# A change to a kernel

A Trainium2 kernel in raw Bass. Each change is traced through the code before it is run; then its result is given, and at the end why.

## The inputs

From the reference program:

~~~python
kernel_name = 'mk_perceiver_d1_seqx_r8_3b9205'
~~~

The reference program's inputs, by name, type and shape:

~~~text
x: float32 [32, 64, 512]
ctx_4096: float32 [32, 128, 512]
L0_xattn_Wq_d: float32 [512, 64]
L0_xattn_W_qk: float32 [64, 512]
L0_xattn_Wkv_d: float32 [512, 32]
L0_xattn_Wv_u: float32 [32, 512]
L0_attn_Wqkv: float32 [512, 384]
L0_attn_bqkv: float32 [384]
L0_attn_Wo: float32 [128, 512]
L0_attn_bo: float32 [512]
L0_ffn_weight: float32 [512, 512]
L0_ffn_hadamard: float32 [512, 512]
~~~

## The kernel

This version passes the check below. Parts that the changes do not touch are left out, as marked.

~~~python
from contextlib import ExitStack
import numpy as np
import concourse.bass as bass
from concourse import mybir
F32 = mybir.dt.float32
BF16 = mybir.dt.bfloat16
ALU = mybir.AluOpType
ACT = mybir.ActivationFunctionType
AX = mybir.AxisListType
P = 128
B, SQ, SKV, E = 32, 64, 128, 512
PAIRS = B // 2
EC = E // P
NH, LAT = 16, 32
LQ = E // 8
D2 = E // 4
EPS = 1e-5
ROUND = 1.5 * 2.0 ** 23
QMAX, QMIN, FLOOR = 7.0, -8.0, 1e-5
LOOP = (2, 6)
def perceiver_kernel(nc, x_rows, x_cols, ctx_cols, wq_d, w_qk, wkv_d, wv_u, wqkv, bqkv, wo, bo, weight, hadamard, out):
    with ExitStack() as ctx:
        def sb(name, shape, dt=F32):
            return ctx.enter_context(nc.sbuf_tensor(name, shape, dt))
        def sem(name):
            return ctx.enter_context(nc.semaphore(name))
        wq_raw = sb("wq_raw", [P, EC, LQ])
        wq_c = sb("wq_c", [P, EC, LQ])
        wkv_s = sb("wkv_s", [P, EC, LAT])
        wqk2 = sb("wqk2", [P, E])
# ... lines 31 to 48 left out
        scale_row = sb("scale_row", [P, E])
        ident = sb("ident", [P, P])
        ident_b = sb("ident_b", [P, P], BF16)
        fold = sb("fold", [P, LAT])
        fold4 = sb("fold4", [P, 4, LAT])
        mean_w = sb("mean_w", [P, P])
        power = sb("power", [P, 1])
        xt = sb("xt", [P, 2, EC, P])
        ct = sb("ct", [P, 2, EC, 2 * SKV])
        xr = sb("xr", [P, 2, E])
        stat1 = sb("stat1", [P, 6])
        mv1 = sb("mv1", [P, 2])
        aux1 = sb("aux1", [P, 1])
        qk_scale = sb("qk_scale", [P, 1])
        lat = sb("lat", [P, P + 2 * SKV])
        q_t = sb("q_t", [P, 2, EC, SQ])
        ckv = sb("ckv", [P, 2, 2 * SKV + 2 * LAT])
        mx = sb("mx", [P, NH])
        nmx = sb("nmx", [P, NH])
        prob = sb("prob", [P, NH, SKV])
        prob_t = sb("prob_t", [P, 4, EC, P])
        sum_a = sb("sum_a", [P, NH])
        rsum = sb("rsum", [P, EC, 4])
        u_t = sb("u_t", [P, EC, P])
        xm = sb("xm", [P, NH, LAT])
        x2 = sb("x2", [P, E])
        stat2 = sb("stat2", [P, 6])
        mv2 = sb("mv2", [P, 2])
        aux2 = sb("aux2", [P, 2])
        rstd2 = sb("rstd2", [P, 1])
        x2n = sb("x2n", [P, E])
        x2b = sb("x2b", [P, E])
        x2t = sb("x2t", [P, EC, P])
        q2 = sb("q2", [P, P])
        k2 = sb("k2", [P, P])
# ... lines 84 to 88 left out
        rsum2 = sb("rsum2", [P, 1])
        p2t = sb("p2t", [P, P])
        o2t = sb("o2t", [P, P])
        x3 = sb("x3", [P, 2, E])
        stat3 = sb("stat3", [P, 6])
        mv3 = sb("mv3", [P, 2])
        aux3 = sb("aux3", [P, 1])
        rstd3 = sb("rstd3", [P, 1])
        floor3 = sb("floor3", [P, 1])
        x3t = sb("x3t", [P, EC, P])
        amax = sb("amax", [P, 1])
        step_raw = sb("step_raw", [P, 1])
        qinv = sb("qinv", [P, 1])
        qscale = sb("qscale", [P, 1])
        z = sb("z", [P, E])
        qi = sb("qi", [P, E], BF16)
        qi_t = sb("qi_t", [P, EC, P], BF16)
        prod = sb("prod", [P, E])
        res = sb("res", [P, 2, E])
        ps = ctx.enter_context(nc.psum_tensor("ps", [P, 8, 512], F32))
        B1, B2, B3, B4 = 4, 5, 6, 7
        qit_bank = ps[:, B4, :].bitcast(BF16)[:, 0:E]
        ld_w = {k: sem("ld_" + k) for k in ("wq", "wkv", "wqk", "wv", "wqkv", "b", "wo", "w", "had")}
        ld_xt = [sem(f"ld_xt{i}") for i in range(2)]
        ld_ct = [sem(f"ld_ct{i}") for i in range(2)]
        ld_xr = [sem(f"ld_xr{i}") for i in range(2)]
        res_free = [sem(f"res_free{i}") for i in range(2)]
        last_stored = sem("last_stored")
        (consts_set, ident_set, zero_wv, mean_made, wq_ready, wabs_done, wscale_done, whalf_done, neg_done,
         tern_done, ternt_made, ternt_read, fold_made, wide_done, row_made, row_read, cb_made, const_ready, bvw_done,
         hmean_made, hmean_read, had_ready, half_int, half_prod, half_res) = [sem(n) for n in (
            "consts_set", "ident_set", "zero_wv", "mean_made", "wq_ready", "wabs_done", "wscale_done", "whalf_done",
            "neg_done", "tern_done", "ternt_made", "ternt_read", "fold_made", "wide_done", "row_made", "row_read",
            "cb_made", "const_ready", "bvw_done", "hmean_made", "hmean_read", "had_ready", "half_int", "half_prod",
            "half_res")]
        made = {k: sem("made_" + k) for k in (
            "lat", "qt", "ckv", "s", "pt", "u", "xo", "x2t", "qk", "v", "s2", "p2t", "o2t", "wo", "x3t", "had", "qit", "int")}
        read = {k: sem("read_" + k) for k in (
            "lat", "qt", "ckv", "pt", "u", "xo", "x2t", "qk", "v", "p2t", "o2t", "wo", "x3t", "had", "qit", "int")}
        done = {k: sem("done_" + k) for k in (
            "stat1", "mv1", "aux1", "qk_scale", "mx", "nmx", "exp", "sum", "rsum", "xm", "stat2", "mv2", "aux2", "rstd2",
            "x2n", "x2b", "mx2", "nmx2", "exp2", "rsum2", "stat3", "mv3", "aux3", "rstd3", "floor3", "amax", "step", "qinv",
            "qi", "qscale", "res")}
        def after(eng, s, pair, per=1):
            if isinstance(pair, int) and pair < 0:
                return
            eng.wait_ge(s, (pair + 1) * per)
        def pipeline(body):
            def at(i):
                body(i, i // 2, i % 2, 0 <= i + 1 < PAIRS, 0 <= i < PAIRS, 0 <= i - 1 < PAIRS, 0 <= i - 2 < PAIRS)
            for i in range(-1, 2 * LOOP[0]):
                at(i)
            return at
        def looped(eng, body):
            at = pipeline(body)
            with eng.Fori(*LOOP) as j:
                body(j * 2, j, 0, True, True, True, True)
                body(j * 2 + 1, j, 1, True, True, True, True)
            for i in range(2 * LOOP[1], PAIRS + 2):
                at(i)
        block = ctx.enter_context(nc.Block())
        @block.sync
        def _(sp):
            def load_cols(pair, par):
                after(sp, made["lat"], pair - 2)
                sp.dma_start(xt[:, par], x_cols[bass.ds(pair, 1)].rearrange("o p c t -> (o p) c t")).then_inc(ld_xt[par], 16)
                sp.dma_start(ct[:, par], ctx_cols[bass.ds(pair, 1)].rearrange("o p c t -> (o p) c t")).then_inc(ld_ct[par], 16)
            def load_rows(pair, par):
                after(sp, read["xo"], pair - 2)
                sp.dma_start(xr[:, par], x_rows[bass.ds(pair, 1)].rearrange("o p e -> (o p) e")).then_inc(ld_xr[par], 16)
            def store(pair, par):
                after(sp, done["res"], pair)
                sp.dma_start(out[bass.ds(pair, 1)].rearrange("o p e -> (o p) e"), res[:, par]).then_inc(res_free[par], 16)
            sp.dma_start(wq_raw[:], wq_d.rearrange("(c p) n -> p c n", p=P)).then_inc(ld_w["wq"], 16)
            sp.dma_start(wkv_s[:], wkv_d.rearrange("(c p) n -> p c n", p=P)).then_inc(ld_w["wkv"], 16)
            load_cols(0, 0)
            for r in range(2):
                sp.dma_start(wqk2[64 * r:64 * r + 64, :], w_qk).then_inc(ld_w["wqk"], 16)
            load_rows(0, 0)
            load_cols(1, 1)
# ... lines 169 to 171 left out
            sp.dma_start(w_rows[:], weight.rearrange("(c p) n -> p c n", p=P)).then_inc(ld_w["w"], 16)
            sp.dma_start(wo_s[:], wo).then_inc(ld_w["wo"], 16)
            sp.wait_ge(zero_wv, 1)
            for r in range(4):
                sp.dma_start(wv_bd[32 * r:32 * r + 32, :, 32 * r:32 * r + 32],
                             wv_u.rearrange("l (c r d) -> l c r d", c=EC, r=4)[:, :, r, :]).then_inc(ld_w["wv"], 16)
            load_rows(1, 1)
            sp.dma_start(had_s[:], hadamard.rearrange("(c p) n -> p c n", p=P)).then_inc(ld_w["had"], 16)
            sp.dma_start(wqkv_s[:], wqkv.rearrange("(c p) n -> p c n", p=P)).then_inc(ld_w["wqkv"], 16)
            load_cols(2, 0)
            def body(i, k, par, front, cross, self_, quant):
                pre = isinstance(i, int)
                if not pre or 3 <= i < PAIRS + 3:
                    store(i - 3, 1 - par)
                if not pre or 0 <= i < PAIRS - 3:
                    load_cols(i + 3, 1 - par)
                if not pre or 1 <= i < PAIRS - 1:
                    load_rows(i + 1, 1 - par)
# ... lines 190 to 198 left out
        def _(pool):
            nc.gpsimd.memset(mean_w[:], 1.0 / E).then_inc(consts_set, 1)
            nc.gpsimd.memset(power[:], -0.5).then_inc(consts_set, 1)
            nc.gpsimd.memset(ident[:], 0.0).then_inc(ident_set, 1)
            nc.gpsimd.memset(ident_b[:], 0.0).then_inc(ident_set, 1)
            nc.gpsimd.memset(p2[:], 0.0).then_inc(consts_set, 1)
# ... lines 205 to 212 left out
            def hadamard_centred():
                pool.wait_ge(hmean_read, 1)
                for c in range(EC):
                    nc.gpsimd.tensor_tensor(had_s[:, c], had_s[:, c], had_mean[:], ALU.subtract).then_inc(had_ready, 1)
            def body(i, k, par, front, cross, self_, quant):
                if self_:
                    after(pool, done["aux2"], i - 1)
# ... lines 220 to 234 left out
                if self_:
                    if isinstance(i, int) and i == 1:
                        pool.wait_ge(const_ready, 1)
                    after(pool, read["wo"], i - 2)
                    nc.gpsimd.tensor_tensor(x2b[:], x2[:], const_row[:], ALU.add).then_inc(done["x2b"], 1)
                if isinstance(i, int) and i == 1:
                    hadamard_centred()
                if front:
                    after(pool, done["aux1"], i + 1)
                    nc.gpsimd.tensor_tensor(qk_scale[:], aux1[:], power[:], ALU.pow).then_inc(done["qk_scale"], 1)
                if quant and not (isinstance(i, int) and i == PAIRS + 1):
                    after(pool, read["int"], i - 2)
                    pool.wait_ge(res_free[par], k * 16)
                    nc.gpsimd.tensor_tensor(res[:, par], prod[:], x3[:, par], ALU.add).then_inc(done["res"], 1)
            looped(pool, body)
        @block.scalar
        def _(act):
            def copy(dst, src):
                return nc.scalar.activation(dst, src, ACT.Copy)
            def body(i, k, par, front, cross, self_, quant):
                def exps(h0, h1):
                    for h in range(h0, h1):
                        last = nc.scalar.activation(prob[:, h, :], ps[:, h // 4, (h % 4) * P:(h % 4) * P + P], ACT.Exp,
                                                    bias=nmx[:, h:h + 1], scale=qk_scale[:])
                    return last
                def pt_copy(r):
                    after(act, made["pt"], i * 4 + r)
                    copy(prob_t[:, r, :, :], ps[:, r, :].rearrange("p (c t) -> p c t", c=EC)).then_inc(read["pt"], 1)
                if cross:
                    after(act, done["nmx"], i * 2)
                    exps(0, 4)
                if quant:
                    after(act, made["x3t"], i - 2)
                    after(act, made["had"], i - 3)
                    copy(x3t[:], ps[:, B2, :].rearrange("p (c t) -> p c t", c=EC)).then_inc(read["x3t"], 1)
                if cross:
                    exps(4, 8).then_inc(done["exp"], 1)
                if front:
                    after(act, made["lat"], i + 1)
                    copy(lat[:], ps[:, B3, 0:P + 2 * SKV]).then_inc(read["lat"], 1)
                if cross:
                    after(act, done["nmx"], i * 2 + 1)
                    exps(8, 12)
                if self_:
                    after(act, made["x2t"], i - 1)
                    copy(x2t[:], ps[:, B2, :].rearrange("p (c t) -> p c t", c=EC)).then_inc(read["x2t"], 1)
                if cross:
                    exps(12, 16).then_inc(done["exp"], 1)
                    if isinstance(i, int) and i == 1:
                        act.wait_ge(hmean_made, 1)
                        copy(had_mean[:], ps[:, B4, :]).then_inc(hmean_read, 1)
                    pt_copy(0)
                    pt_copy(1)
                if self_:
                    after(act, made["qk"], i - 1)
                    if isinstance(i, int) and i == 1:
                        act.wait_ge(ld_w["b"], 64)
                    nc.scalar.activation(q2[:], ps[:, B1, 0:P], ACT.Identity, bias=b_qkv[:, 0:1])
                    nc.scalar.activation(k2[:], ps[:, B1, P:2 * P], ACT.Identity, bias=b_qkv[:, 1:2])\
                        .then_inc(read["qk"], 1)
                    after(act, made["v"], i - 1)
                    copy(v2[:], ps[:, B2, 0:P]).then_inc(read["v"], 1)
                if cross:
                    pt_copy(2)
                    pt_copy(3)
                if front:
                    after(act, made["qt"], i + 1)
                    copy(q_t[:], ps[:, B2, :].rearrange("p (c b q) -> p b c q", c=EC, b=2)).then_inc(read["qt"], 1)
                if self_:
                    after(act, done["nmx2"], i - 1)
                    after(act, done["rsum2"], i - 2)
                    for bb in range(2):
                        h = slice(64 * bb, 64 * bb + 64)
                        nc.scalar.activation(p2[h, h], ps[h, B3, 0:SQ], ACT.Exp, bias=nmx2[h, :], scale=float(D2) ** -0.5,
                                             accum_out=sum2[h, :]).then_inc(done["exp2"], 1)
                if front:
                    after(act, made["ckv"], i + 1)
                    copy(ckv[:, 1 - par], ps[:, B1, 0:2 * SKV + 2 * LAT]).then_inc(read["ckv"], 1)
                if self_:
                    after(act, made["p2t"], i - 1)
                    copy(p2t[:], ps[:, B3, 0:P]).then_inc(read["p2t"], 1)
                if isinstance(i, int) and i == 1:
                    act.wait_ge(row_made, 1)
                    copy(scale_row[:], ps[:, B4, :]).then_inc(row_read, 1)
                if cross:
                    after(act, made["u"], i)
                    after(act, made["xo"], i - 1)
                    copy(u_t[:], ps[:, B2, :].rearrange("p (c t) -> p c t", c=EC)).then_inc(read["u"], 1)
                if isinstance(i, int) and i == 0:
                    for half, bank in ((0, B4), (1, B3)):
                        act.wait_ge(ternt_made, half + 1)
                        copy(tern_t[:, 2 * half:2 * half + 2, :],
                             ps[:, bank, :].bitcast(BF16).rearrange("p (c o) -> p c o", c=2)).then_inc(ternt_read, 1)
                if self_:
                    after(act, made["o2t"], i - 1)
                    after(act, made["wo"], i - 2)
                    copy(o2t[:], ps[:, B3, 0:P]).then_inc(read["o2t"], 1)
            looped(act, body)
        @block.vector
        def _(dve):
            V = nc.vector
            dve.wait_ge(mean_made, 1)
            dve.wait_ge(ld_w["wq"], 16)
            V.tensor_tensor(wq_c[:], wq_raw[:], ps[:, B4, 0:LQ].unsqueeze(1).to_broadcast([P, EC, LQ]),
                            ALU.subtract).then_inc(wq_ready, 1)
            dve.wait_ge(ident_set, 4)
            V.tensor_reduce(fold[:], ident[:].rearrange("p (r l) -> p l r", r=4), AX.X, ALU.add).then_inc(fold_made, 1)
            dve.wait_ge(fold_made, 1)
            V.tensor_copy(fold4[:], fold[:].unsqueeze(1).to_broadcast([P, 4, LAT])).then_inc(fold_made, 1)
            def ternary():
                dve.wait_ge(ld_w["w"], 16)
                V.tensor_reduce(w_abs[:], w_rows[:], AX.X, ALU.add, apply_absolute_value=True).then_inc(wabs_done, 1)
                dve.wait_ge(wabs_done, 1)
                V.tensor_scalar(w_scale[:], w_abs[:], 1.0 / E, FLOOR, ALU.mult, ALU.max).then_inc(wscale_done, 1)
# ... lines 349 to 353 left out
                for c in range(EC):
# ... lines 355 to 358 left out
                    V.scalar_tensor_tensor(tern[:, c, :], w_rows[:, c, :], w_half[:, c:c + 1], w_neg[:], ALU.is_gt,
                                           ALU.subtract).then_inc(tern_done, 1)
            def body(i, k, par, front, cross, self_, quant):
                def largest(pair, half):
                    h = slice(8 * half, 8 * half + 8)
                    V.tensor_reduce(mx[:, h], ps[:, 2 * half:2 * half + 2, :].rearrange("p r (c k) -> p (r c) k", c=EC),
                                    AX.X, ALU.max).then_inc(done["mx"], 1)
                    after(dve, done["qk_scale"], pair)
                    dve.wait_ge(done["mx"], pair * 2 + 1 + half)
                    V.tensor_scalar(nmx[:, h], mx[:, h], qk_scale[:], -1.0, ALU.mult, ALU.mult).then_inc(done["nmx"], 1)
                def sums(half):
                    h = slice(8 * half, 8 * half + 8)
                    dve.wait_ge(done["exp"], i * 2 + 1 + half)
                    V.tensor_reduce(sum_a[:, h], prob[:, h, :], AX.X, ALU.add).then_inc(done["sum"], 1)
                if self_:
# ... lines 374 to 381 left out
                    V.tensor_tensor(x2[:], xm[:].rearrange("p h d -> p (h d)"), xr[:, 1 - par], ALU.add)\
                        .then_inc(read["xo"], 1)
                    after(dve, read["xo"], i - 1)
                    V.bn_stats(stat2[:], x2[:]).then_inc(done["stat2"], 1)
# ... lines 386 to 393 left out
                if isinstance(i, int) and i == 0:
# ... lines 395 to 397 left out
                    dve.wait_ge(cb_made, 1)
                    V.tensor_tensor(const_row[:], ps[:, B4, :], bo_row[:], ALU.add).then_inc(const_ready, 1)
                if quant:
                    after(dve, read["wo"], i - 2)
                    V.bn_stats(stat3[:], x3[:, par]).then_inc(done["stat3"], 1)
                    dve.wait_ge(ld_w["wq"], 16)
                    after(dve, done["stat3"], i - 2)
# ... lines 405 to 418 left out
                    after(dve, done["qinv"], i - 2)
                    V.tensor_scalar(z[:], ps[:, B4, :], qinv[:], ROUND, ALU.mult, ALU.add).then_inc(read["had"], 1)
                    after(dve, read["had"], i - 2)
                    V.tensor_scalar(qi[:], z[:], ROUND, QMAX, ALU.subtract, ALU.min).then_inc(done["qi"], 1)
# ... lines 423 to 426 left out
                if quant:
                    after(dve, made["qit"], i - 2)
                    V.tensor_scalar(qi_t[:], qit_bank.rearrange("p (c t) -> p c t", c=EC), QMIN, None, ALU.max)\
                        .then_inc(read["qit"], 1)
                if front:
                    dve.wait_ge(ld_xr[1 - par], (k + par + 1) * 16)
# ... lines 433 to 438 left out
                    after(dve, done["qk_scale"], i)
                    V.tensor_scalar(aux1[:], mv1[:, 1:2], EPS, float(LAT), ALU.add, ALU.mult).then_inc(done["aux1"], 1)
                if self_:
                    after(dve, made["s2"], i - 1)
                    V.tensor_reduce(mx2[:], ps[:, B3, 0:SQ], AX.X, ALU.max).then_inc(done["mx2"], 1)
                    after(dve, done["mx2"], i - 1)
                    V.tensor_scalar(nmx2[:], mx2[:], -float(D2) ** -0.5, None, ALU.mult).then_inc(done["nmx2"], 1)
# ... lines 446 to 453 left out
                if quant:
# ... lines 455 to 460 left out
                    if isinstance(i, int) and i == 2:
                        dve.wait_ge(row_read, 1)
                    if isinstance(i, int) and i == PAIRS + 1:
                        for h in range(2):
# ... lines 465 to 472 left out
                    else:
                        V.scalar_tensor_tensor(prod[:], ps[:, B4, :], qscale[:], scale_row[:], ALU.mult, ALU.mult)\
                            .then_inc(read["int"], 1)
                if front:
                    after(dve, made["s"], i + 1)
                    largest(i + 1, 0)
                if self_:
# ... lines 480 to 483 left out
                    V.scalar_tensor_tensor(x3[:, 1 - par], ps[:, B3, :], rsum2[:], x2b[:], ALU.mult, ALU.add)\
                        .then_inc(read["wo"], 1)
            looped(dve, body)
        @block.tensor
        def _(pe):
            def keep_busy(count, bank):
                for _ in range(count):
                    pe.matmul(ps[:, bank, 0:P], mean_w[:], mean_w[:], start=True, stop=True)
            pe.wait_ge(consts_set, 3)
            keep_busy(4, 0)
            pe.wait_ge(ld_w["wq"], 16)
            for c in range(EC):
                mm = pe.matmul(ps[:, B4, 0:LQ], mean_w[:], wq_raw[:, c, :], start=(c == 0), stop=(c == EC - 1))
            mm.then_inc(mean_made, 1)
            keep_busy(1, 0)
            pe.wait_ge(ident_set, 4)
            pe.wait_ge(wq_ready, 1)
            def wide_bias():
                pe.wait_ge(bvw_done, 1)
                pe.wait_ge(ld_w["wo"], 16)
                pe.matmul(ps[:, B4, :], bv_wide[:], wo_s[:], start=True, stop=True).then_inc(cb_made, 1)
            def wide_scale():
                pe.wait_ge(wide_done, 1)
                pe.wait_ge(hmean_read, 1)
                for o in range(EC):
                    mm = pe.matmul(ps[:, B4, o * P:(o + 1) * P], w_wide[:, o, :], ident[:], start=True, stop=True)
                mm.then_inc(row_made, 1)
            def hadamard_mean():
                pe.wait_ge(ld_w["had"], 16)
                pe.wait_ge(ternt_read, 1)
                for c in range(EC):
                    mm = pe.matmul(ps[:, B4, :], mean_w[:], had_s[:, c, :], start=(c == 0), stop=(c == EC - 1))
                mm.then_inc(hmean_made, 1)
            def ternary_transposed(half, bank):
                pe.wait_ge(tern_done, EC)
                if half == 0:
                    pe.wait_ge(const_ready, 1)
                else:
                    pe.wait_ge(read["lat"], 2)
                for c in range(2):
                    for o in range(EC):
                        col = (EC * c + o) * P
                        mm = pe.transpose(ps[:, bank, :].bitcast(BF16)[:, col:col + P],
                                          tern[:, o, (2 * half + c) * P:(2 * half + c + 1) * P], ident_b[:])
                mm.then_inc(ternt_made, 1)
            def body(i, k, par, front, cross, self_, quant):
                first = isinstance(i, int)
                def transposed(r):
                    if r % 2 == 0:
                        pe.wait_ge(done["exp"], i * 2 + r // 2 + 1)
                    for c in range(EC):
                        mm = pe.transpose(ps[:, r, c * P:(c + 1) * P], prob[:, 4 * r + c, :], ident[:])
                    mm.then_inc(made["pt"], 1)
                if self_:
                    after(pe, read["u"], i - 1)
                    if first and i == 1:
                        pe.wait_ge(ld_w["wv"], 64)
                    for c in range(EC):
                        mm = pe.matmul(ps[:, B1, c * P:(c + 1) * P], u_t[:, c, :], wv_bd[:, c, :], start=True, stop=True)
                    mm.then_inc(made["xo"], 1)
                if quant:
                    if first and i == PAIRS + 1:
                        keep_busy(3, 0)
                    after(pe, read["wo"], i - 2)
                    for c in range(EC):
                        mm = pe.transpose(ps[:, B2, c * P:(c + 1) * P], x3[:, par, c * P:(c + 1) * P], ident[:])
                    mm.then_inc(made["x3t"], 1)
                if front:
                    if first and i == 1:
                        pe.wait_ge(ternt_read, 2)
                    pe.wait_ge(ld_xt[1 - par], (k + par + 1) * 16)
                    for h in range(2):
                        for t in range(2):
                            c = 2 * t + h
                            pe.matmul(ps[64 * t:64 * t + 64, B3, 0:P], wq_c[:, c, :], xt[:, 1 - par, c, :],
                                      start=(h == 0), stop=(h == 1))
                    pe.wait_ge(ld_ct[1 - par], (k + par + 1) * 16)
                    if first and i == -1:
                        pe.wait_ge(ld_w["wkv"], 16)
                    for c in range(EC):
                        mm = pe.matmul(ps[32 * c:32 * c + 32, B3, P:P + 2 * SKV], wkv_s[:, c, :], ct[:, 1 - par, c, :],
                                       start=True, stop=True)
                    mm.then_inc(made["lat"], 1)
                if first and i == 1:
                    hadamard_mean()
                if quant:
                    if first and i >= PAIRS:
                        keep_busy(2, 0)
                    after(pe, read["x3t"], i - 2)
                    after(pe, read["int"], i - 3)
                    if first and i == 2:
                        pe.wait_ge(row_read, 1)
                        pe.wait_ge(had_ready, EC)
                    for c in range(EC):
                        mm = pe.matmul(ps[:, B4, :], x3t[:, c, :], had_s[:, c, :], start=(c == 0), stop=(c == EC - 1))
                    mm.then_inc(made["had"], 1)
                if self_:
                    after(pe, done["x2n"], i - 1)
                    for c in range(EC):
                        mm = pe.transpose(ps[:, B2, c * P:(c + 1) * P], x2n[:, c * P:(c + 1) * P], ident[:])
                    mm.then_inc(made["x2t"], 1)
                def projected():
                    if first and i == -1:
                        pe.wait_ge(ld_w["wqk"], 32)
                        pe.wait_ge(fold_made, 2)
                    for c in range(EC):
                        mm = pe.matmul(ps[:, B2, c * P:(c + 1) * P], wqk2[:, c * P:(c + 1) * P], lat[:, 0:P],
                                       start=True, stop=True)
                    mm.then_inc(made["qt"], 1)
                    pe.matmul(ps[:, B1, 0:2 * SKV], fold4[:].rearrange("p r l -> p (r l)"), lat[:, P:P + 2 * SKV],
                              start=True, stop=True)
                    for bb in range(2):
                        mm = pe.matmul(ps[:, B1, 2 * SKV + LAT * bb:2 * SKV + LAT * (bb + 1)],
                                       lat[:, P + SKV * bb:P + SKV * (bb + 1)], fold[:], start=True, stop=True)
                    mm.then_inc(made["ckv"], 1)
                if cross:
                    if first and i == 0:
                        keep_busy(10, B1)
                    transposed(0)
                    transposed(1)
                if first and i == 0:
                    after(pe, read["lat"], i + 1)
                    projected()
                    wide_bias()
                if self_:
                    if first and i == PAIRS:
                        keep_busy(2, 0)
                    after(pe, read["x2t"], i - 1)
                    if first and i == 1:
                        pe.wait_ge(ld_w["wqkv"], 16)
                    for s in range(2):
                        for c in range(EC):
                            mm = pe.matmul(ps[:, B1, s * P:(s + 1) * P], wqkv_s[:, c, s * P:(s + 1) * P], x2t[:, c, :],
                                           start=(c == 0), stop=(c == EC - 1))
                    mm.then_inc(made["qk"], 1)
                    for c in range(EC):
                        mm = pe.matmul(ps[:, B2, 0:P], x2t[:, c, :], wqkv_s[:, c, 2 * P:3 * P],
                                       start=(c == 0), stop=(c == EC - 1))
                    mm.then_inc(made["v"], 1)
                if quant:
                    if first and i == PAIRS + 1:
                        keep_busy(10, 0)
                    after(pe, done["qi"], i - 2)
                    for c in range(EC):
                        mm = pe.transpose(qit_bank[:, c * P:(c + 1) * P], qi[:, c * P:(c + 1) * P], ident_b[:])
                    mm.then_inc(made["qit"], 1)
                if cross:
                    transposed(2)
                    transposed(3)
                if first and i == 0:
                    keep_busy(4, B3)
                if first and i == 1:
                    wide_scale()
                if self_:
                    if first and i == PAIRS:
                        keep_busy(2, 0)
                    after(pe, read["qk"], i - 1)
                    if front:
                        after(pe, read["lat"], i + 1)
                    for bb in range(2):
                        h = slice(64 * bb, 64 * bb + 64)
                        mm = pe.matmul(ps[h, B3, 0:SQ], q2[:, h], k2[:, h], start=True, stop=True)
                    mm.then_inc(made["s2"], 1)
                    if first and i == PAIRS:
                        keep_busy(5, 0)
                if front and not (first and i == 0):
                    if first and i == -1:
                        keep_busy(1, 0)
                    after(pe, read["lat"], i + 1)
                    if self_:
                        after(pe, read["v"], i - 1)
                    projected()
                    if first and i == -1:
                        keep_busy(2, 0)
                if cross:
                    pe.wait_ge(read["pt"], i * 4 + 4)
                    if front:
                        after(pe, read["qt"], i + 1)
                    elif self_:
                        after(pe, read["v"], i - 1)
                    for bb in range(2):
                        for r in range(4):
                            mm = pe.matmul(ps[32 * r:32 * r + 32, B2, :].rearrange("p (c t) -> p c t", c=EC)
                                           [:, :, 64 * bb:64 * bb + 64],
                                           ckv[:, par, 2 * SKV + LAT * bb:2 * SKV + LAT * (bb + 1)],
                                           prob_t[:, r, :, 64 * bb:64 * bb + 64], start=True, stop=True)
                    mm.then_inc(made["u"], 1)
                if self_:
                    after(pe, done["exp2"], i - 1, 2)
                    pe.transpose(ps[:, B3, 0:P], p2[:], ident[:]).then_inc(made["p2t"], 1)
                if quant:
                    if first and i == PAIRS + 1:
                        keep_busy(2, 0)
                    after(pe, read["qit"], i - 2)
                    if first and i == PAIRS + 1:
                        for h in range(2):
                            for c in range(EC):
                                mm = pe.matmul(ps[:, B4 - h, 0:E // 2], qi_t[:, c, :],
                                               tern_t[:, c, h * E // 2:(h + 1) * E // 2], start=(c == 0), stop=(c == EC - 1))
                            mm.then_inc(half_int, 1)
                    else:
                        for c in range(EC):
                            mm = pe.matmul(ps[:, B4, :], qi_t[:, c, :], tern_t[:, c, :], start=(c == 0), stop=(c == EC - 1))
                        mm.then_inc(made["int"], 1)
                if self_:
                    after(pe, read["p2t"], i - 1)
                    after(pe, read["v"], i - 1)
                    pe.matmul(ps[:, B3, 0:P], v2[:], p2t[:], start=True, stop=True).then_inc(made["o2t"], 1)
                if front:
                    after(pe, read["qt"], i + 1)
                    after(pe, read["ckv"], i + 1)
                    if cross:
                        pe.wait_ge(read["pt"], i * 4 + 4)
                    for c in range(EC):
                        for r in range(4):
                            g = slice(32 * r, 32 * r + 32)
                            for bb in range(2):
                                mm = pe.matmul(ps[64 * bb:64 * bb + 64, r, c * P:(c + 1) * P], q_t[g, bb, c, :],
                                               ckv[g, 1 - par, bb * SKV:(bb + 1) * SKV], start=True, stop=True)
                    mm.then_inc(made["s"], 1)
# ... lines 704 to 706 left out
                if self_:
                    if first and i == PAIRS:
                        keep_busy(1, 0)
                    after(pe, read["o2t"], i - 1)
                    pe.matmul(ps[:, B3, :], o2t[:], wo_s[:], start=True, stop=True).then_inc(made["wo"], 1)
            looped(pe, body)
def kernel(x, ctx_4096, L0_xattn_Wq_d, L0_xattn_W_qk, L0_xattn_Wkv_d, L0_xattn_Wv_u, L0_attn_Wqkv, L0_attn_bqkv,
# ... lines 714 to 727 left out
    for name, a in named:
        a = np.ascontiguousarray(a)
        arrays[name] = a
        args.append(nc.dram_tensor(name, a.shape, mybir.dt.from_np(a.dtype), kind="ExternalInput").ap())
    args.append(nc.dram_tensor("y", (PAIRS, P, E), F32, kind="ExternalOutput").ap())
# ... lines 733 to 736 left out
~~~

## The check

Each version is built for the chip and then run in the instruction-level simulator with its race detector on. The run must end, and the outputs must be finite and agree with the reference within bounds. A version can fail by a data race, a semaphore race, a deadlock, NaN or inf, wrong values, a read of memory that it has not written, or a refusal by the build. The simulator fills memory that was never written with NaN and refuses most reads of bytes that still belong to an earlier tile.

## Change 1, to the kernel above

~~~diff
--- before.py
+++ after.py
@@ -62,7 +62,8 @@
         qk_scale = sb("qk_scale", [P, 1])
         lat = sb("lat", [P, P + 2 * SKV])
         q_t = sb("q_t", [P, 2, EC, SQ])
-        ckv = sb("ckv", [P, 2, 2 * SKV + 2 * LAT])
+        ckv = sb("ckv", [P, 2, 2 * SKV])
+        ckv_k = sb("ckv_k", [P, 2, LAT])
         mx = sb("mx", [P, NH])
         nmx = sb("nmx", [P, NH])
         prob = sb("prob", [P, NH, SKV])
@@ -107,6 +108,8 @@
         res = sb("res", [P, 2, E])
         ps = ctx.enter_context(nc.psum_tensor("ps", [P, 8, 512], F32))
         B1, B2, B3, B4 = 4, 5, 6, 7
+        def front_banks(i):
+            return (B2, B1) if isinstance(i, int) and i == 0 else (0, 1)
         qit_bank = ps[:, B4, :].bitcast(BF16)[:, 0:E]
         ld_w = {k: sem("ld_" + k) for k in ("wq", "wkv", "wqk", "wv", "wqkv", "b", "wo", "w", "had")}
         ld_xt = [sem(f"ld_xt{i}") for i in range(2)]
@@ -122,9 +125,9 @@
             "cb_made", "const_ready", "bvw_done", "hmean_made", "hmean_read", "had_ready", "half_int", "half_prod",
             "half_res")]
         made = {k: sem("made_" + k) for k in (
-            "lat", "qt", "ckv", "s", "pt", "u", "xo", "x2t", "qk", "v", "s2", "p2t", "o2t", "wo", "x3t", "had", "qit", "int")}
+            "lat", "qt", "ckv", "ckvk", "s", "pt", "u", "xo", "x2t", "qk", "v", "s2", "p2t", "o2t", "wo", "x3t", "had", "qit", "int")}
         read = {k: sem("read_" + k) for k in (
-            "lat", "qt", "ckv", "pt", "u", "xo", "x2t", "qk", "v", "p2t", "o2t", "wo", "x3t", "had", "qit", "int")}
+            "lat", "qt", "ckv", "ckvk", "pt", "u", "xo", "x2t", "qk", "v", "p2t", "o2t", "wo", "x3t", "had", "qit", "int")}
         done = {k: sem("done_" + k) for k in (
             "stat1", "mv1", "aux1", "qk_scale", "mx", "nmx", "exp", "sum", "rsum", "xm", "stat2", "mv2", "aux2", "rstd2",
             "x2n", "x2b", "mx2", "nmx2", "exp2", "rsum2", "stat3", "mv3", "aux3", "rstd3", "floor3", "amax", "step", "qinv",
@@ -266,12 +269,17 @@
                 if quant:
                     after(act, made["x3t"], i - 2)
                     after(act, made["had"], i - 3)
-                    copy(x3t[:], ps[:, B2, :].rearrange("p (c t) -> p c t", c=EC)).then_inc(read["x3t"], 1)
+                    copy(x3t[:], ps[:, B4, :].rearrange("p (c t) -> p c t", c=EC)).then_inc(read["x3t"], 1)
                 if cross:
                     exps(4, 8).then_inc(done["exp"], 1)
                 if front:
                     after(act, made["lat"], i + 1)
-                    copy(lat[:], ps[:, B3, 0:P + 2 * SKV]).then_inc(read["lat"], 1)
+                    copy(lat[:], ps[:, B2, 0:P + 2 * SKV]).then_inc(read["lat"], 1)
+                if cross:
+                    after(act, made["ckvk"], i)
+                    after(act, made["u"], i - 1)
+                    copy(ckv_k[:], ps[:, B3, 0:2 * P].rearrange("p (b l) -> p b l", b=2)[:, :, 0:LAT])\
+                        .then_inc(read["ckvk"], 1)
                 if cross:
                     after(act, done["nmx"], i * 2 + 1)
                     exps(8, 12)
@@ -299,7 +307,7 @@
                     pt_copy(3)
                 if front:
                     after(act, made["qt"], i + 1)
-                    copy(q_t[:], ps[:, B2, :].rearrange("p (c b q) -> p b c q", c=EC, b=2)).then_inc(read["qt"], 1)
+                    copy(q_t[:], ps[:, front_banks(i)[0], :].rearrange("p (c b q) -> p b c q", c=EC, b=2)).then_inc(read["qt"], 1)
                 if self_:
                     after(act, done["nmx2"], i - 1)
                     after(act, done["rsum2"], i - 2)
@@ -309,7 +317,7 @@
                                              accum_out=sum2[h, :]).then_inc(done["exp2"], 1)
                 if front:
                     after(act, made["ckv"], i + 1)
-                    copy(ckv[:, 1 - par], ps[:, B1, 0:2 * SKV + 2 * LAT]).then_inc(read["ckv"], 1)
+                    copy(ckv[:, 1 - par], ps[:, front_banks(i)[1], 0:2 * SKV]).then_inc(read["ckv"], 1)
                 if self_:
                     after(act, made["p2t"], i - 1)
                     copy(p2t[:], ps[:, B3, 0:P]).then_inc(read["p2t"], 1)
@@ -519,7 +527,7 @@
                 if half == 0:
                     pe.wait_ge(const_ready, 1)
                 else:
-                    pe.wait_ge(read["lat"], 2)
+                    pe.wait_ge(read["ckvk"], 1)
                 for c in range(2):
                     for o in range(EC):
                         col = (EC * c + o) * P
@@ -541,44 +549,55 @@
                     for c in range(EC):
                         mm = pe.matmul(ps[:, B1, c * P:(c + 1) * P], u_t[:, c, :], wv_bd[:, c, :], start=True, stop=True)
                     mm.then_inc(made["xo"], 1)
-                if quant:
-                    if first and i == PAIRS + 1:
-                        keep_busy(3, 0)
-                    after(pe, read["wo"], i - 2)
-                    for c in range(EC):
-                        mm = pe.transpose(ps[:, B2, c * P:(c + 1) * P], x3[:, par, c * P:(c + 1) * P], ident[:])
-                    mm.then_inc(made["x3t"], 1)
-                if front:
-                    if first and i == 1:
-                        pe.wait_ge(ternt_read, 2)
+                if front:
                     pe.wait_ge(ld_xt[1 - par], (k + par + 1) * 16)
                     for h in range(2):
                         for t in range(2):
                             c = 2 * t + h
-                            pe.matmul(ps[64 * t:64 * t + 64, B3, 0:P], wq_c[:, c, :], xt[:, 1 - par, c, :],
+                            pe.matmul(ps[64 * t:64 * t + 64, B2, 0:P], wq_c[:, c, :], xt[:, 1 - par, c, :],
                                       start=(h == 0), stop=(h == 1))
+                if quant:
+                    if first and i == PAIRS + 1:
+                        keep_busy(3, 0)
+                    after(pe, read["wo"], i - 2)
+                    after(pe, read["int"], i - 3)
+                    if first and i == 2:
+                        pe.wait_ge(row_read, 1)
+                    for c in range(EC):
+                        mm = pe.transpose(ps[:, B4, c * P:(c + 1) * P], x3[:, par, c * P:(c + 1) * P], ident[:])
+                    mm.then_inc(made["x3t"], 1)
+                if front:
                     pe.wait_ge(ld_ct[1 - par], (k + par + 1) * 16)
                     if first and i == -1:
                         pe.wait_ge(ld_w["wkv"], 16)
                     for c in range(EC):
-                        mm = pe.matmul(ps[32 * c:32 * c + 32, B3, P:P + 2 * SKV], wkv_s[:, c, :], ct[:, 1 - par, c, :],
+                        mm = pe.matmul(ps[32 * c:32 * c + 32, B2, P:P + 2 * SKV], wkv_s[:, c, :], ct[:, 1 - par, c, :],
                                        start=True, stop=True)
                     mm.then_inc(made["lat"], 1)
+                if cross:
+                    after(pe, read["ckv"], i)
+                    if quant:
+                        after(pe, read["wo"], i - 2)
+                    if first and i == 1:
+                        pe.wait_ge(ternt_read, 2)
+                    for bb in range(2):
+                        mm = pe.transpose(ps[:, B3, bb * P:(bb + 1) * P], ckv[:, par, bb * SKV:(bb + 1) * SKV], ident[:])
+                    mm.then_inc(made["ckvk"], 1)
                 if first and i == 1:
                     hadamard_mean()
                 if quant:
                     if first and i >= PAIRS:
                         keep_busy(2, 0)
                     after(pe, read["x3t"], i - 2)
-                    after(pe, read["int"], i - 3)
                     if first and i == 2:
-                        pe.wait_ge(row_read, 1)
                         pe.wait_ge(had_ready, EC)
                     for c in range(EC):
                         mm = pe.matmul(ps[:, B4, :], x3t[:, c, :], had_s[:, c, :], start=(c == 0), stop=(c == EC - 1))
                     mm.then_inc(made["had"], 1)
                 if self_:
                     after(pe, done["x2n"], i - 1)
+                    if front:
+                        after(pe, read["lat"], i + 1)
                     for c in range(EC):
                         mm = pe.transpose(ps[:, B2, c * P:(c + 1) * P], x2n[:, c * P:(c + 1) * P], ident[:])
                     mm.then_inc(made["x2t"], 1)
@@ -586,16 +605,15 @@
                     if first and i == -1:
                         pe.wait_ge(ld_w["wqk"], 32)
                         pe.wait_ge(fold_made, 2)
-                    for c in range(EC):
-                        mm = pe.matmul(ps[:, B2, c * P:(c + 1) * P], wqk2[:, c * P:(c + 1) * P], lat[:, 0:P],
+                    qb, fb = front_banks(i)
+                    if cross and not (first and i == 0):
+                        pe.wait_ge(read["pt"], i * 4 + 2)
+                    for c in range(EC):
+                        mm = pe.matmul(ps[:, qb, c * P:(c + 1) * P], wqk2[:, c * P:(c + 1) * P], lat[:, 0:P],
                                        start=True, stop=True)
                     mm.then_inc(made["qt"], 1)
-                    pe.matmul(ps[:, B1, 0:2 * SKV], fold4[:].rearrange("p r l -> p (r l)"), lat[:, P:P + 2 * SKV],
-                              start=True, stop=True)
-                    for bb in range(2):
-                        mm = pe.matmul(ps[:, B1, 2 * SKV + LAT * bb:2 * SKV + LAT * (bb + 1)],
-                                       lat[:, P + SKV * bb:P + SKV * (bb + 1)], fold[:], start=True, stop=True)
-                    mm.then_inc(made["ckv"], 1)
+                    pe.matmul(ps[:, fb, 0:2 * SKV], fold4[:].rearrange("p r l -> p (r l)"), lat[:, P:P + 2 * SKV],
+                              start=True, stop=True).then_inc(made["ckv"], 1)
                 if cross:
                     if first and i == 0:
                         keep_busy(10, B1)
@@ -638,8 +656,8 @@
                     if first and i == PAIRS:
                         keep_busy(2, 0)
                     after(pe, read["qk"], i - 1)
-                    if front:
-                        after(pe, read["lat"], i + 1)
+                    if cross:
+                        after(pe, read["ckvk"], i)
                     for bb in range(2):
                         h = slice(64 * bb, 64 * bb + 64)
                         mm = pe.matmul(ps[h, B3, 0:SQ], q2[:, h], k2[:, h], start=True, stop=True)
@@ -650,22 +668,21 @@
                     if first and i == -1:
                         keep_busy(1, 0)
                     after(pe, read["lat"], i + 1)
-                    if self_:
-                        after(pe, read["v"], i - 1)
                     projected()
                     if first and i == -1:
-                        keep_busy(2, 0)
+                        keep_busy(2, B3)
                 if cross:
                     pe.wait_ge(read["pt"], i * 4 + 4)
-                    if front:
+                    after(pe, read["ckvk"], i)
+                    if first and i == 0:
                         after(pe, read["qt"], i + 1)
-                    elif self_:
+                    if self_:
                         after(pe, read["v"], i - 1)
                     for bb in range(2):
                         for r in range(4):
                             mm = pe.matmul(ps[32 * r:32 * r + 32, B2, :].rearrange("p (c t) -> p c t", c=EC)
                                            [:, :, 64 * bb:64 * bb + 64],
-                                           ckv[:, par, 2 * SKV + LAT * bb:2 * SKV + LAT * (bb + 1)],
+                                           ckv_k[:, bb, :],
                                            prob_t[:, r, :, 64 * bb:64 * bb + 64], start=True, stop=True)
                     mm.then_inc(made["u"], 1)
                 if self_:
~~~

### Trace

1. Hunks, in order.
 - `ckv` shrinks to `[P, 2, 2*SKV]`, and new `ckv_k` `[P, 2, LAT]` appears.
 - `front_banks(i)` gives (B2, B1) only for static i = 0, else (0, 1).
 - Semaphores `made["ckvk"]` and `read["ckvk"]` are added.
 - ACT: the x3t copy reads B4 and the lat copy reads B2. A new `ckv_k` copy reads B3. The `q_t` and `ckv` copies read `front_banks`.
 - `ternary_transposed(1, ...)` waits for `read["ckvk"]` >= 1.
 - PE: lat moves to B2 and x3t to B4. `ckv` is transposed into B3, and the `read["int"]` and `row_read` waits move up. x2t gains a `read["lat"]` wait.
 - `projected` targets `front_banks` with a `read["pt"]` wait and drops the two `fold` matmuls.
 - s2 swaps `read["lat"]` for `read["ckvk"]`. `keep_busy(2, 0)` becomes `keep_busy(2, B3)` at i = -1. The u waits change and u reads `ckv_k`.

2. Space and semaphores. `ckv` loses 512 B per partition and `ckv_k` adds 256 B, so SBUF shrinks. The named semaphores come to 18 + 25 + 19 + 17 + 31 = 110, below the 256 on the core, of which some are reserved.

3. Does `ckv_k` hold the old values? `fold4` repeats `fold` four times, so row (r, l) of `ckv` at column t is the sum over p of fold[p,l]·lat[p,t]. The transpose puts t on partitions and (r, l) on 128 columns, and the copy takes `[:, :, 0:LAT]`, which is r = 0. The removed matmul gave lat.T @ fold, the same numbers. The transpose has fp32 input, fp32 `ident` and fp32 output. Output columns 0:256 lie in one bank. u's operand `ckv_k[:, bb, :]` is [128, 32], as before.

4. B2 over time. Lat for i+1 is written at the start of body(i).
 - At i = -1 the bank is fresh. At i = 0 it held lat 0, released by `after(pe, read["lat"], i + 1)` at i = -1.
 - At i = 1 and later it held u of pair i-1, and `after(pe, read["u"], i - 1)` stands ahead of xo.
 - x2t then waits for `read["lat"]` when front holds. At i = 15 and 16 there is no lat, and `read["u"]` covers it.
 - v follows `read["x2t"]`, and u follows `read["v"]`.
 - At i = 0 `projected` writes q into B2 after `read["lat"]` >= 2, and u waits for `read["qt"]` >= 2.
 
 B2 has a reader wait before each reuse.

5. Accumulation in B2: h = 0 starts both 64-partition halves and h = 1 accumulates. The x3t transposes that now sit before the ct matmuls go to B4. The ct matmuls start later on other columns, after the Wq sums are complete, so clearing bits loses nothing.

6. B4 over time. x3t of pair i-2 needs the previous contents read.
 - Bodies i >= 3: they are int of pair i-3, and `after(pe, read["int"], i - 3)` now precedes the transposes.
 - i = 2: they are the scale row. `pe.wait_ge(row_read, 1)` moved up too.
 - The had matmul then waits for `read["x3t"]`, qit for `done["qi"]` (behind z's read), and int for `read["qit"]`.
 - i = 17 waits for `read["int"]` of pair 14, which is 15, made by the ordinary branch at i = 16. The two halves go to B4 and B3, and B3's last wo was released by `read["wo"]` of pair 15.

7. B3 over time. The ckvk transposes at i overwrite what body(i-1) left.
 - i = 0: only the two `keep_busy` matmuls of i = -1, from the same engine and with no reader.
 - i = 1: the second half of `tern_t`. `ternt_read` >= 2 is waited for immediately before.
 - i >= 2: wo of pair i-2, covered by `read["wo"]` under quant, which holds from i = 2 to i = 15 wherever cross does.
 
 s2 waits for `read["ckvk"]` under cross. At i = 16 cross is false, but the quant wait on `read["wo"]` of pair 14 clears the bank.

8. Suspicion: at i = 0 `keep_busy(4, B3)` writes columns 0:P, where ckvk of pair 0 sits, and no `read["ckvk"]` wait stands ahead of it. PE does pass `transposed(2)` first, which waits for `done["exp"]` >= 2. That count comes from `exps(12, 16)`, queued on ACT behind the `ckv_k` copy. The Trainium skill's TensorE page calls the ACT queue strict FIFO, and an increment attached to an engine instruction fires at completion. Hence the copy has finished reading B3 before the count is 2. The exp waits already cover heads without their own increment in the same way. Closed by that wait.

9. `ternary_transposed(1)` wants `read["ckvk"]` >= 1, met in body(0). Its call is in left-out lines 704 to 706, but ACT's `ternt_made` waits sit in body(0), after the `ckv_k` copy. Even so, the moved `ternt_read` wait at i = 1 is satisfied by ACT work of i = 0.

10. Banks 0 and 1.
 - i = -1: `keep_busy(1, 0)` precedes q in bank 0, and the later filler was moved to B3, so q survives until its copy. s waits for `read["qt"]` and `read["ckv"]`.
 - i = 1: PE waits for `read["pt"]` >= 6. That is four from pair 0 plus copies r = 0, 1 of pair 1, so both banks are drained.
 - i = 9: the value is 38, by the same reckoning. Banks 2 and 3 may still be in copy, but they are not touched.
 - s waits for `read["pt"]` i*4+4 as well.
 - i = 0: `projected` comes right after `transposed(0)` and `transposed(1)`, which fill banks 0 and 1. `front_banks(0)` diverts it to B2 and B1, and ACT reads the same pair. `keep_busy(10, B1)` comes earlier on PE.
 - Later bank-0 fillers begin at i = 16, with no front left.

11. B1: xo at i = 1 overwrites ckv of pair 1, and s in body(0) waited for `read["ckv"]` >= 2. Later xo overwrites qk of pair i-2, released by the `read["qk"]` wait before s2.

12. SBUF reuse.
 - `ckv_k` is overwritten after `made["u"]` of pair i-1. u of pair i waits for `read["ckvk"]`.
 - `ckv[:, 1-par]` is rewritten after `made["ckv"]` of i+1, which follows on PE both s and the ckvk transpose of pair i-1. The same page says matmuls complete in program order.
 - The transpose waits for `read["ckv"]` >= i+1.
 - `lat` is rewritten after `made["lat"]` of i+1, behind the previous `projected`.

13. Deadlock. ACT now blocks on `made["ckvk"]` before `exps(8, 12)`. PE reaches it through `read["u"]` i-1, `read["wo"]` i-2, `read["int"]` i-3 and `read["ckv"]` i, all signalled in body(i-1), plus loads. `read["int"]` i-3 precedes `read["wo"]` i-2 on the vector queue, so it adds no new cycle. x2t's `read["lat"]` comes from an ACT copy ahead of the `ckv_k` copy. `projected`'s pt wait needs only copies 0 and 1, which need transposes 0 and 1 already issued. ACT's qt wait follows pt copies 2 and 3, whose transposes precede `projected` for i >= 1; at i = 0 they follow it on PE, and that early `projected` needs only `read["lat"]`. The left-out vector lines might add waits, but the diff does not alter them.

14. Nothing found stays open. The riskiest new access is the B3 transpose of `ckv` against `keep_busy(4, B3)` at i = 0, closed by the `done["exp"]` wait in `transposed(2)`. Next comes `projected` in banks 0 and 1, closed by `read["pt"]` i*4+2. The forecast is that the version passes.

Verdict before the run: it passes the check (chance of passing: 88 in 100).

### Result

The version passed the check. It also gave the right result on a Trainium2 chip.

## Why change 1 passed

A near version failed with a data race:

~~~text
PsumBankConflict: PSUM bank conflict (core 0): Activation READ(ps) and the earlier PE WRITE(ps) both use PSUM bank 0, partitions 0-31, and nothing orders them: the earlier instruction is PE instruction #25 and engine Activation is only synchronized with PE instructions through #22.
Prior Instruction I-1983 :  PE Matmult out=[dt.float32@ps_set:[[4096, 128], [1, 128]]] in=[dt.float32@mean_w_set:[[128, 128], [1, 128]], dt.float32@mean_w_set:[[128, 128], [1, 128]]] start_tensor_calc=True stop_tensor_calc=True tile_size=(128, 128) tile_position=(0, 0) 
[cut]
~~~

From that version to this one:

~~~diff
--- before.py
+++ after.py
@@ -671,5 +671,5 @@
                     projected()
                     if first and i == -1:
-                        keep_busy(2, 0)
+                        keep_busy(2, B3)
                 if cross:
                     pe.wait_ge(read["pt"], i * 4 + 4)
~~~

The easiest break is the first trip. At i = -1 `front_banks` returns (0, 1), so `projected()` puts the q projection in bank 0, and ACT reads it with `copy(q_t[:], ps[:, front_banks(i)[0], :]...)` behind `made["qt"]`. The filler issued after `projected()` has no wait on that copy. Here it is `keep_busy(2, B3)`, a bank with no reader at that point, since lat moved to B2.

The near version kept `keep_busy(2, 0)`. Its message reports an Activation read of bank 0 against a PE matmul of `mean_w` by `mean_w`, PE #25, with Activation synchronized only through #22. Counting printed PE matmuls from 1: 4 + 4 + 1 before the body, 4 + 4 for lat, 1 filler and 4 for q make 22; the `fold4` matmul is 23 and the fillers are 24 and 25. The reader is thus likely the `q_t` copy. In the kernel before the change q sat in B2, which protected the same filler line.

The rule is in the message and the Trainium skill's PSUM page: two engines may not use one bank and quadrant unordered. The filler also overwrites columns 0:P of q. The near version has no chip run.

The trace in hindsight. The forecast was right. Step 10 decided it: it says the later filler "was moved to B3, so q survives until its copy", which is the near version's fault. The count of 110 semaphores, the 512 B and 256 B, the pt values 6 and 38, and the 15 at i = 17 all recount. Step 14 ranked the B3 filler at i = 0 first, and step 8's `done["exp"]` wait does close it. The pass settles, for these inputs, the doubt left in step 13 about the left-out vector lines, and step 9's about where `ternary_transposed(1)` is called, which rested on left-out lines.

To carry over. When a change moves a result to another PSUM bank, check every filler matmul issued between the producer and its reader's copy, the first trip included, for the new bank number.
